# A change to a kernel

A Trainium2 kernel in raw Bass. Each change is traced through the code before it is run; then its result is given, and at the end why.

## The inputs

The reference program's inputs, by name, type and shape:

~~~text
x: float32 [8, 256, 128]
ctx_1024: float32 [8, 256, 128]
pos_BxS2: int32 [8, 256]
mask_Bx1xSxS2_ik1: int32 [8, 1, 256, 256]
mask_Bx1x1xS2_ff1: float32 [8, 1, 1, 256]
L0_attn_head_dim_mask: int32 [128]
L0_attn_w_q: float32 [128, 128]
L0_attn_w_k: float32 [128, 128]
L0_attn_w_v: float32 [128, 128]
L0_attn_w_o: float32 [128, 128]
L0_xattn_wq: float32 [128, 128]
L0_xattn_wk: float32 [128, 128]
L0_xattn_wv: float32 [128, 128]
L0_xattn_wo: float32 [128, 128]
L0_xattn_bq: float32 [128]
L0_xattn_bk: float32 [128]
L0_xattn_bv: float32 [128]
L0_xattn_bo: float32 [128]
L0_ffn_Wg: float32 [128, 8]
L0_ffn_W1: float32 [8, 128, 512]
L0_ffn_b1: float32 [8, 512]
L0_ffn_W2: float32 [8, 512, 128]
L0_ffn_b2: float32 [8, 128]
L1_attn_w_aq: float32 [128, 8, 128]
L1_attn_w_ak: float32 [128, 8, 128]
L1_attn_w_av: float32 [128, 8, 128]
L1_attn_w_ao: float32 [8, 128, 128]
L1_xattn_W_Q: float32 [128, 128]
L1_xattn_b_Q: float32 [128]
L1_xattn_W_K: float32 [128, 128]
L1_xattn_b_K: float32 [128]
L1_xattn_W_V: float32 [128, 128]
L1_xattn_b_V: float32 [128]
L1_xattn_W_O: float32 [128, 128]
L1_xattn_b_O: float32 [128]
L1_ffn_w_gate: int32 [384, 128]
L1_ffn_w_up: int32 [384, 128]
L1_ffn_w_down: int32 [128, 384]
L2_attn_W_in: float32 [128, 32]
L2_attn_b_in: float32 [32]
L2_attn_W_dt1: float32 [128, 64]
L2_attn_b_dt1: float32 [64]
L2_attn_W_dt2: float32 [64, 128]
L2_attn_b_dt2: float32 [128]
L2_attn_A: float32 [1, 1, 128, 16]
L2_attn_D: float32 [128]
L2_xattn_w_q: float32 [128, 128]
L2_xattn_b_q: float32 [128]
L2_xattn_w_k: float32 [128, 128]
L2_xattn_b_k: float32 [128]
L2_xattn_w_v: float32 [128, 128]
L2_xattn_b_v: float32 [128]
L2_xattn_w_o: float32 [128, 128]
L2_xattn_b_o: float32 [128]
L2_ffn_q_w: float32 [128, 128]
L2_ffn_q_b: float32 [128]
L2_ffn_k_w: float32 [128, 64]
L2_ffn_k_b: float32 [64]
L2_ffn_v_w: float32 [128, 64]
L2_ffn_v_b: float32 [64]
L2_ffn_o_w: float32 [128, 128]
L2_ffn_o_b: float32 [128]
L2_ffn_router_w: float32 [128, 8]
L2_ffn_router_b: float32 [8]
L2_ffn_w1: float32 [8, 128, 256]
L2_ffn_b1: float32 [8, 256]
L2_ffn_w2: float32 [8, 256, 128]
L2_ffn_b2: float32 [8, 128]
L3_attn_q_w: float32 [128, 128]
L3_attn_q_b: float32 [128]
L3_attn_k_w: float32 [128, 128]
L3_attn_k_b: float32 [128]
L3_attn_v_w: float32 [128, 128]
L3_attn_v_b: float32 [128]
L3_attn_out_w: float32 [128, 128]
L3_attn_out_b: float32 [128]
L3_attn_rel_emb: float32 [32, 16]
L3_attn_grep_w: float32 [8, 8]
L3_attn_grep_b: float32 [8]
L3_attn_grep_a: float32 [1, 16, 1, 1]
L3_xattn_Wq: float32 [128, 128]
L3_xattn_bq: float32 [128]
L3_xattn_Wk: float32 [128, 128]
L3_xattn_bk: float32 [128]
L3_xattn_Wv: float32 [128, 128]
L3_xattn_bv: float32 [128]
L3_xattn_Wo: float32 [128, 128]
L3_xattn_bo: float32 [128]
L3_ffn_w_gate: float32 [512, 128]
L3_ffn_w_up: float32 [512, 128]
L3_ffn_w_down: float32 [128, 512]
~~~

## The kernel

This version passes the check below. Parts that the changes do not touch are left out, as marked.

~~~python
from contextlib import ExitStack
import concourse.bass as bass
from concourse import mybir
F32 = mybir.dt.float32
BF16 = mybir.dt.bfloat16
F32R = mybir.dt.float32r
I32 = mybir.dt.int32
U32 = mybir.dt.uint32
ALU = mybir.AluOpType
ACT = mybir.ActivationFunctionType
AX = mybir.AxisListType
P = 128
B = 8
S = 256
D = 128
NT = B * S // P
BIG = 1.0e30
E = 8
CAPACITY = 256
# ... lines 20 to 28 left out
        self.bias, self.rope, self.causal, self.clip, self.keymask = bias, rope, causal, clip, keymask
# ... lines 30 to 142 left out
def weight_places():
# ... lines 144 to 149 left out
    place = {"const": 0}
# ... lines 151 to 155 left out
class Line:
    def __init__(self, eng, sem):
        self.eng, self.sem, self.n = eng, sem, 0
    def did(self, ins):
        ins.then_inc(self.sem, 1)
        self.n += 1
    def wait(self):
        self.eng.wait_ge(self.sem, self.n)
    def step(self, ins):
        self.did(ins)
        self.wait()
PAIRS = 8
# ... lines 168 to 209 left out
        each.update(xT_psum=1, xT=1)
    if n[-1] != "r":
        each.update(var=1, rstd=1)
# ... lines 213 to 219 left out
def due(g, offset, per=PAIRS):
    b, rest = divmod(g - offset, per)
# ... lines 222 to 236 left out
def decoder(nc, wpack, x_in, ctx_in, mask_in, kmask_in, pos_in, hdm_in, wint_in, out):
    ctx = ExitStack()
    with ctx:
# ... lines 240 to 242 left out
        def sem(name):
            if name not in sems:
                sems[name] = ctx.enter_context(nc.semaphore(name))
            return sems[name]
        W = sb("W", [P, WIDTH])
        x_tok = sb("x_tok", [P, NT, D])
# ... lines 249 to 251 left out
        QT = sb("QT", [P, 8, S])
# ... lines 253 to 272 left out
        onesb = sb("onesb", [P, P], BF16)
        onesf = sb("onesf", [P, P])
        tri = sb("tri", [P, P], BF16)
# ... lines 276 to 278 left out
        big = sb("big", [P, 8192])
# ... lines 280 to 296 left out
        slot_of = sb("slot_of", [P, 2, NT], I32)
        combT = sb("combT", [E, S])
        rt = sb("rt", [P, 6, NT, E])
        rts = sb("rts", [P, 6, NT])
        ohb = sb("ohb", [P, 2, NT, E], BF16)
# ... lines 302 to 310 left out
        PS = ctx.enter_context(nc.psum_tensor("PS", [P, 8, 512], F32))
# ... lines 312 to 315 left out
        x_done = sem("x_done")
        w_in = (sem("w_in_even"), sem("w_in_odd"), sem("w_in_const"))
        def loaded(g):
            if g == "const":
                return w_in[2], 16
            k = STAGES.index(g)
            return w_in[k % 2], 16 * sum(s in SPAN for s in STAGES[k % 2:k + 1:2])
        x_loaded, ctx_loaded, small_loaded = sem("x_loaded"), sem("ctx_loaded"), sem("small_loaded")
        consts, dve_consts = sem("consts"), sem("dve_consts")
# ... lines 325 to 331 left out
        def w(name, a=0, b=None, rows=P):
            at, n, g = COLS[name]
            at += PLACE[g] - SPAN[g][0]
            b = n if b is None else b
            return W[0:rows, at + a:at + b]
        ident = w("ident")
        mask_row = W[64:65, PLACE["const"] + COLS["mask_row"][0]:PLACE["const"] + COLS["mask_row"][0] + P]
        def tile2(i, b=None):
            return x_tok[:, bass.ds(2 * i, 2), :]
        base = {s: 8 * k + 1 for k, s in enumerate(STAGES)}
        last_x = 8 * len(STAGES) + 1
        def x_ready(n, b):
            return x_done, base[n] if n in ("L0a", "L3x") else base[n] - B + b + 1
        def chunk(what, t):
            if what in ("decay", "gain"):
                at = 1024 * (t % 4 + (4 if what == "gain" else 0))
                return big[:, at:at + 1024]
            return (QT if what == "x" else V)[:, :, :].rearrange("p a b -> p (a b)")[:, 1024 * (t % 2):1024 * (t % 2) + 1024]
        def ffn_xT(b):
            return QT[:, 6 + b % 2, :]
# ... lines 352 to 363 left out
        def row_scales(b):
            return rt[:, 0, b, 0:2], rt[:, 1, b, 0:2], rt[:, 2, b, 0:2]
# ... lines 366 to 395 left out
        fetched = big[:, 4096:8192].rearrange("p (k t d) -> p k t d", k=2, t=NT)
# ... lines 397 to 408 left out
        def place(m):
# ... lines 410 to 427 left out
        def _(sp):
            sp.dma_start(x_tok[:, :, :], x_in).then_inc(x_loaded, 16)
            def load(g):
                if g in SPAN:
                    a, b = SPAN[g]
                    sp.dma_start(W[:, PLACE[g]:PLACE[g] + b - a], wpack[:, a:b]).then_inc(loaded(g)[0], 16)
# ... lines 434 to 441 left out
            for k, s in enumerate(STAGES):
                if k + 1 < len(STAGES):
                    sp.wait_ge(x_done, base[s])
# ... lines 445 to 448 left out
                if s == "L0f":
                    by_slot = x_slots.rearrange("(c p) d -> p c d", p=P)
                    sp.wait_ge(sem("L0f_scattered"), 16 * 2 * NT)
                    for k, (a, b) in enumerate(((0, 4), (4, 16))):
                        sp.dma_start(big[:, a * P:b * P].rearrange("p (c d) -> p c d", d=D), by_slot[:, a:b, :])\
                          .then_inc(sem(f"L0f_in{k}"), 16)
                    for e in range(E):
                        sp.wait_ge(sem("L0f_copied"), y_copied(e))
                        sp.dma_start(y_slots[CAPACITY * e:CAPACITY * (e + 1), :].rearrange("(j p) d -> p j d", p=P),
# ... lines 458 to 464 left out
            sp.wait_ge(x_done, last_x - 2)
            sp.dma_start(out[:, 0:12, :], x_tok[:, 0:12, :]).then_inc(out_sent, 16)
            sp.wait_ge(x_done, last_x)
            sp.dma_start(out[:, 12:16, :], x_tok[:, 12:16, :]).then_inc(out_sent, 16)
            sp.wait_ge(out_sent, 32)
        @block.gpsimd
        def _(pool):
# ... lines 472 to 481 stand in the diff
                nc.gpsimd.memset(causalT[:, :], 0.0).then_inc(consts, 1)
                pool.wait_ge(consts, EARLY + 3)
                nc.gpsimd.affine_select(out=SEL[:, :, :], in_=SEL[:, :, :], compare_op=ALU.not_equal, fill=1.0,
                                        base=0, pattern=[[-1, 16], [0, P]], channel_multiplier=1).then_inc(consts, 1)
                pool.wait_ge(consts, EARLY + 4)
                nc.gpsimd.affine_select(out=causal[:, :, :], in_=causal[:, :, :], compare_op=ALU.is_ge, fill=-BIG,
                                        base=0, pattern=[[128, 2], [-1, S]], channel_multiplier=1).then_inc(consts, 1)
                pool.wait_ge(consts, EARLY + 5)
                nc.gpsimd.affine_select(out=causalT[:, :], in_=causalT[:, :], compare_op=ALU.is_ge, fill=-BIG,
                                        base=0, pattern=[[1, P]], channel_multiplier=-1).then_inc(consts, 1)
# ... lines 492 to 494 left out
            def turned_stage(a):
# ... lines 496 to 498 left out
                def skip(i):
                    pool.wait_ge(sem("t_xb"), at("t_xb", i - 1)) if i >= 2 else None
                    if a.pool_tail and i >= 2:
                        pool.wait_ge(x_done, base[n] + i - 1)
                    elif a.tail and i >= 2:
                        pool.wait_ge(sem("t_y_read"), at("t_y_read", i - 1))
                    pool.wait_ge(*x_ready(n, i))
# ... lines 506 to 509 left out
                def residual(b):
                    pool.wait_ge(sem("t_y_read"), at("t_y_read", b + 1))
                    pool.wait_ge(sem("t_xb"), at("t_xb", b + 1))
                    if b:
                        pool.wait_ge(x_done, base[n] + b)
                    nc.gpsimd.tensor_tensor(res[:, :, :], resb[:, :, :], XB[:, b % 2, :, :], ALU.add).then_inc(sem("t_sum"), 1)
                def normalise(b):
# ... lines 517 to 520 left out
                    ins.then_inc(x_done, 1)
# ... lines 522 to 528 left out
                pool.wait_ge(*loaded(n))
# ... lines 530 to 564 left out
            def wide_stage(a):
# ... lines 566 to 574 left out
                def rotate(u):
                    pool.wait_ge(sem("w_swap"), at("w_swap", u + 1))
                    nc.gpsimd.tensor_tensor(RTW[:, u % 4, 1, :], QT[:, u % 4, :], w(f"{n}_sink"), ALU.mult).then_inc(sem("w_turned_k"), 1)
# ... lines 578 to 581 left out
                pool.wait_ge(*loaded(n))
# ... lines 583 to 589 left out
            def L2a():
# ... lines 591 to 596 left out
                def root(b):
                    pool.wait_ge(sem("var"), before(n, "var") + b + 1)
                    if b:
                        pool.wait_ge(x_done, base[n] + b)
# ... lines 601 to 608 left out
            def twice(i):
                if i >= 2:
                    pool.wait_ge(sem("L2f_first"), i - 1)
                pool.wait_ge(*x_ready("L2f", i))
                nc.gpsimd.tensor_scalar(XB[:, i % 2, :, :], x_tok[:, 2 * i:2 * i + 2, :], 2.0, None, ALU.mult)\
# ... lines 614 to 620 left out
            def L0f():
                n = "L0f"
                def fetch(i):
                    if i >= 3:
                        pool.wait_ge(sem(f"{n}_combined"), i - 2)
                    for t in (2 * i, 2 * i + 1):
                        for k in range(2):
                            nc.gpsimd.indirect_dma_start(fetched[:, k, t, :], None, y_slots,
# ... lines 629 to 638 stand in the diff
                pool.wait_ge(sem(f"{n}_stored"), 16 * E)
                for i in range(B + 2):
                    if i < B:
                        fetch(i)
                    if i >= 2:
                        inverse_root(n, i - 2)
            def L1f():
                n = "L1f"
                for b in range(B):
                    inverse_root(n, b)
                    pool.wait_ge(sem("rstd"), before(n, "rstd") + b + 1)
                    for j in range(2):
                        ins = nc.gpsimd.tensor_scalar(x_tok[:, 2 * b + j, :], res[:, j, :], mv[:, j, 0:1], rstd[:, j:j + 1],
                                                      ALU.subtract, ALU.mult)
                    ins.then_inc(x_done, 1)
            def L3a():
                n = "L3a"
                pool.wait_ge(*loaded(n))
                pool.wait_ge(x_done, base[n])
                nc.gpsimd.tensor_tensor(On[:, :, :].rearrange("p a (b d) -> p (a b) d", b=8), x_tok[:, :, :],
                                        w(f"{n}_bo").unsqueeze(1).broadcast_to([P, NT, D]), ALU.add).then_inc(sem(f"{n}_xb"), 1)
# ... lines 660 to 670 left out
            def L3f():
                n = "L3f"
                def subtract(b):
# ... lines 674 to 679 left out
                def normalise(b):
# ... lines 681 to 685 left out
                    ins.then_inc(x_done, 1)
# ... lines 687 to 710 left out
        def _(pe):
            pe.wait_ge(*loaded("const"))
            pe.wait_ge(dve_consts, 1)
            def wide_stage(a):
# ... lines 715 to 717 left out
                def fold():
                    pe.wait_ge(*loaded(n))
# ... lines 720 to 727 left out
                def turn_x(b):
                    pe.wait_ge(*x_ready(n, b))
                    if b == 0:
                        if a.causal:
                            pe.wait_ge(consts, CONSTS)
# ... lines 733 to 822 left out
            def turned_stage(a):
# ... lines 824 to 842 left out
                def turn_x(b):
                    if b == 0:
                        pe.wait_ge(*loaded(n))
                        pe.wait_ge(ctx_loaded, 16)
                        y_taken()
                    pe.wait_ge(*x_ready(n, b))
# ... lines 849 to 856 left out
                def spread_angles(b):
                    if b == 0:
                        pe.wait_ge(*loaded(n))
# ... lines 860 to 965 left out
                def scores(gm, ge):
# ... lines 967 to 975 left out
                    if e and ge >= LATE_PAIRS:
                        pe.wait_ge(sem("t_max"), at("t_max", PAIRS * B))
# ... lines 978 to 1022 left out
                def values(T):
                    b, t = T // 4, T % 4
                    pe.wait_ge(sem("t_probs"), at("t_probs", (4 if a.clip else 2) * (T + 1)))
# ... lines 1026 to 1042 left out
                def turn_outputs(b, part):
                    if part == 0:
                        pe.wait_ge(sem("t_outputs"), at("t_outputs", 4 // G * (b + 1)))
                        pe.wait_ge(sem("t_stack"), at("t_stack", min(4 * (b + 2) + (1 if a.clip else 3), 4 * B)))
# ... lines 1047 to 1079 left out
                for g in range(first_step(a), last_step(a)):
# ... lines 1081 to 1085 left out
                    def outputs_of(part):
                        if (b := due(g, a.out_at + part - a.clip)) is not None:
# ... lines 1088 to 1103 left out
                    if a.clip:
                        outputs_of(1)
                        turns_of_outputs()
                        units_of()
                        if (b := due(g, X_AT)) is not None:
                            turn_x(b)
                        if (b := due(g, CAP_AT)) is not None:
# ... lines 1111 to 1116 stand in the diff
                            turn_shift((g - 3) // 2)
                        units_of()
                        outputs_of(0)
                    else:
                        outputs_of(1)
                        turns_of_outputs()
# ... lines 1123 to 1128 left out
                    if not a.clip:
                        if g < 0:
                            stream_on(MAXB[0], 4 * (g % 2))
                        elif n == "L3x" and g == 0:
                            pe.wait_ge(sem("L3f_wsum"), 1)
                            nc.tensor.matmul(PS[:, OUTB, 0:3], onesf[:, :], rts[:, 4, 0:3], start=True, stop=True)\
                              .then_inc(sem("L3f_wmean_psum"), 1)
                        elif g < PAIRS:
                            if n == "L3x":
                                pe.wait_ge(sem("L3f_wmean"), 1)
                            if n != "L3x" or g >= 3:
                                stream_on(OUTB, 4)
                        elif g >= PAIRS * B:
# ... lines 1142 to 1171 stand in the diff
                        pe.wait_ge(sem(f"{n}_copied"), x_copied(e - 2))
                    for j in range(2):
                        mm = nc.tensor.transpose(PS[:, (2, 6)[e % 2], j * P:(j + 1) * P], slot_x(e)[:, j, :], ident)
                    mm.then_inc(sem(f"{n}_xe_psum"), 1)
                def first_layer(e):
                    pe.wait_ge(sem(f"{n}_copied"), x_copied(e))
# ... lines 1178 to 1183 left out
                def second_layer(e):
# ... lines 1185 to 1188 left out
                    for j in range(2):
                        for c in range(4):
                            nc.tensor.matmul(PS[:, bank, j * P:(j + 1) * P], QT[:, hidden(e, c), j * P:(j + 1) * P],
# ... lines 1192 to 1195 left out
                pe.wait_ge(consts, CONSTS)
# ... lines 1197 to 1205 left out
            def L2f():
# ... lines 1207 to 1212 left out
                mm.then_inc(sem(f"{n}_lg_psum"), 1)
# ... lines 1214 to 1255 left out
            def scan_turn_x(b):
                pe.wait_ge(*x_ready("L2a", b))
                if b == 0:
                    pe.wait_ge(*loaded("L2a"))
# ... lines 1260 to 1276 left out
            def L1f():
                n = "L1f"
                GATE, UP, XTB = 0, 2, 4
                def turn(b):
                    pe.wait_ge(x_done, base[n] - B + b + 1)
# ... lines 1282 to 1379 left out
            def L3a():
# ... lines 1381 to 1440 left out
                pe.wait_ge(*loaded(n))
                pe.wait_ge(x_done, base[n])
# ... lines 1443 to 1520 left out
        def _(act):
# ... lines 1522 to 1525 left out
            def wide_stage(a):
# ... lines 1527 to 1529 left out
                def scale_output():
                    act.wait_ge(*loaded(n))
# ... lines 1532 to 1542 left out
                def copy_x(b):
                    act.wait_ge(sem("t_xT_psum"), at("t_xT_psum", b + 1))
                    nc.scalar.copy(OT[:, b, :], PS[:, XVB, 0:S]).then_inc(sem("t_xT"), 1)
# ... lines 1546 to 1575 left out
                def copy_pt(u):
# ... lines 1577 to 1580 left out
                    nc.scalar.copy(PTW[:, u % 4, 0:cols], PS[:, PTB[u % 2], 0:cols]).then_inc(sem("w_pt"), 1)
# ... lines 1582 to 1597 left out
            def turned_stage(a):
# ... lines 1599 to 1609 left out
                def outputs(T):
# ... lines 1611 to 1616 left out
                    nc.scalar.copy(OT[:, 4 + 2 * (b % 2) + t // a.shared, :], PS[:, OUTB, 0:S]).then_inc(sem("t_outputs"), 1)
# ... lines 1618 to 1627 left out
                def copy_cap(b):
                    act.wait_ge(sem("t_cap_psum"), at("t_cap_psum", b + 1))
                    if b >= 2:
                        act.wait_ge(sem("t_clipped"), at("t_clipped", PAIRS * (b - 1)))
                    nc.scalar.copy(capT[:, b % 2, :], PS[:, SHB, :]).then_inc(sem("t_capT"), 1)
                def copy_x(b):
# ... lines 1634 to 1640 left out
                    nc.scalar.copy(xT[:, :], PS[:, SHB, 0:S]).then_inc(sem("t_xT"), 1)
                def copy_rot(b):
# ... lines 1643 to 1645 left out
                    nc.scalar.copy(ROT, PS[:, SHB, :]).then_inc(sem("t_rot"), 1)
                def high(b, k):
                    x, t0 = "qk"[k % 2], 2 * (k // 2)
                    if b >= 2:
                        act.wait_ge(sem("t_turned"), at("t_turned", PAIRS * (b - 2) + 4 * (k // 2 + 1)))
# ... lines 1651 to 1657 left out
                def copy_on(b):
# ... lines 1659 to 1661 left out
                    nc.scalar.copy(xs[0:rows, :, :].rearrange("p j c -> p (j c)"), PS[0:rows, SHB, 0:S]).then_inc(sem("t_oT"), 1)
                def copy_y(b):
# ... lines 1664 to 1666 left out
                    nc.scalar.copy(resb[:, :, :].rearrange("p j c -> p (j c)"), PS[:, SHB, 0:S]).then_inc(sem("t_y_read"), 1)
# ... lines 1668 to 1671 left out
                act.wait_ge(*loaded(n))
                act.wait_ge(sem("t_ready"), TURNED.index(n) + 1)
                for g in range(first_step(a), last_step(a)):
# ... lines 1675 to 1679 left out
                    else:
# ... lines 1681 to 1683 left out
                        if 0 <= g - a.lag < PAIRS * B:
# ... lines 1685 to 1691 left out
                    if a.clip:
                        for u in range(4):
                            if (b := due(g, a.unit_at[u] + 1)) is not None:
                                high(b, u)
                    if (b := due(g, a.ot_at)) is not None:
                        copy_on(b)
                    if not a.tail and (b := due(g, a.y_at)) is not None:
                        add_bias(b)
                    if a.pool_tail and (b := due(g, a.y_at)) is not None:
# ... lines 1701 to 1712 stand in the diff
                    act.wait_ge(sem(f"{n}_h_psum"), e + 1)
                    if e >= 2:
                        act.wait_ge(sem(f"{n}_ye"), e - 1)
                    for c in range(4):
                        ins = nc.scalar.activation(QT[:, hidden(e, c), :],
                                                   PS[:, (GA, GB)[e % 2] + c // 2, (c % 2) * S:(c % 2 + 1) * S],
                                                   ACT.Gelu_apprx_tanh, bias=w(f"{n}_b1", 4 * e + c, 4 * e + c + 1))
                    ins.then_inc(sem(f"{n}_h"), 1)
            def L2f():
                n = "L2f"
                turned_stage(ATTNS[n])
                def gelu(k):
# ... lines 1725 to 1728 left out
                    for c in range(2):
                        ins = nc.scalar.activation(QT[:, 2 * (k % 4) + c, :], PS[:, k % 4, c * S:(c + 1) * S], ACT.Gelu,
                                                   bias=w(f"{n}_b1", 2 * e + c, 2 * e + c + 1))
                    ins.then_inc(sem(f"{n}_h"), 1)
                act.wait_ge(sem("logits_shifted"), {"L0f": 1, "L2f": 2}[n])
                nc.scalar.activation(rt[:, 1, :, :], rt[:, 0, :, :], ACT.Exp).then_inc(sem("logits_exp"), 1)
                for k in range(B * E):
                    gelu(k)
                    if k % E == 4:
# ... lines 1738 to 1740 left out
                        nc.scalar.copy(combT[:, :], PS[0:E, 7, 0:S]).then_inc(sem(f"{n}_combT"), 1)
            def scan_turned_x(b):
# ... lines 1743 to 1745 left out
                nc.scalar.copy(xN(b), PS[:, 7, 0:S]).then_inc(sem("L2a_x"), 1)
            def scan_projected(b):
# ... lines 1748 to 1750 left out
                else:
                    act.wait_ge(*loaded("L2a"))
# ... lines 1753 to 1764 left out
            def L1f():
                n = "L1f"
                for b in range(B):
# ... lines 1768 to 1770 left out
                    nc.scalar.activation(QT[:, 0:3, :], halves_of(0), ACT.Silu).then_inc(sem(f"{n}_silu"), 1)
# ... lines 1772 to 1777 left out
            def L2a():
# ... lines 1779 to 1790 left out
                def scaled(t):
# ... lines 1792 to 1802 left out
                act.wait_ge(*loaded(n))
# ... lines 1804 to 1818 left out
            def L3a():
                n = "L3a"
                act.wait_ge(*loaded(n))
                def copy_x(c):
                    act.wait_ge(sem(f"{n}_front_psum"), c + 1)
                    nc.scalar.copy(QT[:, 2 * c:2 * c + 2, :].rearrange("p a b -> p (a b)"), PS[:, c, :]).then_inc(sem(f"{n}_front"), 1)
# ... lines 1825 to 1849 left out
                for g in range(4):
                    act.wait_ge(sem(f"{n}_shift"), g + 1)
                    for k in range(4):
                        ins = nc.scalar.activation(group_tiles(x_tok, g)[:, k, :], group_sum(g)[:, k, :], ACT.Identity,
                                                   bias=group_small(g, 44, 4)[:, k:k + 1], scale=group_small(g, 40, 4)[:, k:k + 1])
                        if k % 2:
                            ins.then_inc(x_done, 1)
            def L3f():
                n = "L3f"
                def copy_n(b):
                    act.wait_ge(sem(f"{n}_nT_psum"), b + 1)
                    nc.scalar.copy(n_turned(b)[:, 0:S], PS[:, 6, :].bitcast(BF16)[:, 0:S]).then_inc(sem(f"{n}_nT"), 1)
                def silu(b):
                    for j in range(2):
# ... lines 1864 to 1866 left out
                        nc.scalar.activation(h_of(QT, b, j), PS[:, 2 * j, :], ACT.Silu,
                                             scale=rts[:, 2, 2 * b + j:2 * b + j + 1]).then_inc(sem(f"{n}_silu"), 1)
# ... lines 1869 to 1892 left out
        def _(dve):
            dve.wait_ge(small_loaded, 96)
            dve.wait_ge(*loaded("const"))
            line = Line(dve, sem("t_dve"))
            nc.vector.tensor_copy(identb[:, :], ident).then_inc(dve_consts, 1)
            nc.vector.tensor_copy(hdm[:, :], hdm_i[:, :]).then_inc(dve_consts, 1)
            dve.wait_ge(x_loaded, 16)
            nc.vector.memset(veps[:, :], 0.0).then_inc(x_done, 1)
# ... lines 1901 to 1903 left out
            def moments(ch, bo, res=res):
# ... lines 1905 to 1909 left out
                ch.wait()
# ... lines 1911 to 1913 left out
                ch.wait()
                nc.vector.tensor_scalar(veps[:, :], mv[:, :, 1], 1e-5, None, ALU.add).then_inc(sem("var"), 1)
            def normalise(s, i, ch, res=res):
                dve.wait_ge(sem("rstd"), before(s, "rstd") + i + 1)
                for j in range(2):
# ... lines 1919 to 1923 left out
                    else:
                        ch.wait()
                        ins.then_inc(x_done, 1)
            def scalings(n):
                dve.wait_ge(*loaded(n))
                for k, x in enumerate("qk"):
                    line.did(nc.vector.tensor_scalar(NB[:, k, :], w(f"{n}_b{x}"), w(f"nlo_{x}"), None, ALU.mult))
                line.wait()
                dve.sem_inc(sem("t_ready"), 1)
            def wide_stage(a):
# ... lines 1934 to 1956 left out
                def inverse(u):
                    dve.wait_ge(sem("t_probs"), at("t_probs", u + 1))
                    nc.vector.reciprocal(rsum[:, u % 16, :], sums[:, u % 16, :]).then_inc(sem("w_inverse"), 1)
                def residual(b):
                    dve.wait_ge(sem("t_values"), at("t_values", H * (b + 1)))
                    nc.vector.tensor_tensor((res, resb)[b % 2][:, :, :], both(PS[:, YB, 0:S]),
                                            x_tok[:, 2 * b:2 * b + 2, :], ALU.add).then_inc(sem("t_y_read"), 1)
                dve.wait_ge(*loaded(n))
                for s in range(W_X_AT, H * B + W_LAST):
# ... lines 1966 to 1977 left out
                    if (b := due(s, H - 1 + W_Y_AT, H)) is not None:
                        dve.wait_ge(sem("t_y_read"), at("t_y_read", b + 1))
                        if b:
                            dve.wait_ge(x_done, base[n] + b)
                        moments(line, None, (res, resb)[b % 2])
            def turned_stage(a):
# ... lines 1984 to 1995 left out
                def shift(T):
# ... lines 1997 to 2003 left out
                    nc.vector.tensor_tensor(lo, m, hi, ALU.subtract).then_inc(sem("t_shift"), 1)
# ... lines 2005 to 2024 left out
                def clip(g):
                    dve.wait_ge(sem("t_turned"), at("t_turned", g + 1))
                    if g % PAIRS == 0:
                        dve.wait_ge(sem("t_capT"), at("t_capT", g // PAIRS + 1))
# ... lines 2029 to 2107 left out
                if n == "L3x":
                    scalings(n)
                    dve.wait_ge(x_done, base[n])
                for g in range(first_step(a), last_step(a)):
# ... lines 2112 to 2144 left out
                    if a.pool_tail:
                        if (b := due(g, a.y_at + 1)) is not None:
                            dve.wait_ge(sem("t_sum"), at("t_sum", b + 1))
                            if b:
                                dve.wait_ge(x_done, base[n] + b)
# ... lines 2150 to 2191 left out
            def top2(T, ch, count=None):
                def r(k):
                    return rt[:, k, 0:T, :]
                def c(k):
                    return rts[:, k, 0:T]
                def wide(k):
                    return c(k).unsqueeze(2).broadcast_to([P, T, E])
                ch.step(nc.vector.tensor_reduce(c(0), r(1), AX.X, ALU.add))
                ch.step(nc.vector.reciprocal(c(1), c(0)))
                ch.step(nc.vector.tensor_tensor(r(1), r(1), wide(1), ALU.mult))
                for k in range(2):
                    ch.step(nc.vector.tensor_reduce(c(2 + k), r(1), AX.X, ALU.max))
                    ch.step(nc.vector.tensor_tensor(r(4), r(1), wide(2 + k), ALU.is_equal))
                    ch.step(nc.vector.tensor_tensor(r(4), r(4), w("w8").unsqueeze(1).broadcast_to([P, T, E]), ALU.mult))
                    ch.step(nc.vector.tensor_reduce(c(4), r(4), AX.X, ALU.max))
                    ch.step(nc.vector.tensor_tensor(r(2 + k), r(4), wide(4), ALU.is_equal))
                    if k == 0:
                        ch.step(nc.vector.scalar_tensor_tensor(r(1), r(2), -2.0, r(1), ALU.mult, ALU.add))
            def shares(T, ch, eps):
                def c(k):
                    return rts[:, k, 0:T]
                ch.step(nc.vector.tensor_tensor(c(4), c(2), c(3), ALU.add))
                ch.step(nc.vector.tensor_scalar(c(4), c(4), eps, None, ALU.add))
                ch.step(nc.vector.reciprocal(c(5), c(4)))
                for k in (2, 3):
                    ch.did(nc.vector.tensor_tensor(c(k), c(k), c(5), ALU.mult))
                ch.wait()
            def weigh(T, ch, eps, dst, sig):
                shares(T, ch, eps)
                for k in (2, 3):
                    ch.did(nc.vector.tensor_tensor(rt[:, k, 0:T, :], rt[:, k, 0:T, :],
                                                   rts[:, k, 0:T].unsqueeze(2).broadcast_to([P, T, E]), ALU.mult))
                ch.wait()
# ... lines 2225 to 2280 stand in the diff
                        dve.wait_ge(sem(f"{n}_h_psum"), e - 1)
                    nc.vector.tensor_copy(slot_xT(e), PS[:, (2, 6)[e % 2], 0:S]).then_inc(sem(f"{n}_copied"), 1)
                def copy_y(e):
                    dve.wait_ge(sem(f"{n}_ye"), e + 1)
                    nc.vector.tensor_copy(slot_y(e), PS[:, (5, 7)[e % 2], 0:S]).then_inc(sem(f"{n}_copied"), 1)
# ... lines 2286 to 2291 left out
                def combine(i):
                    r = (res, resb)[i % 2]
                    dve.wait_ge(sem(f"{n}_fetched{i % 3}"), 64 * (i // 3 + 1))
                    for j in range(2):
                        line.did(nc.vector.scalar_tensor_tensor(r[:, j, :], fetched[:, 0, 2 * i + j, :], rts[:, 2, 2 * i + j:2 * i + j + 1],
                                                                x_tok[:, 2 * i + j, :], ALU.mult, ALU.add))
                    line.wait()
                    for j in range(2):
                        ins = nc.vector.scalar_tensor_tensor(r[:, j, :], fetched[:, 1, 2 * i + j, :], rts[:, 3, 2 * i + j:2 * i + j + 1],
# ... lines 2301 to 2309 left out
            def L2f():
                n = "L2f"
                turned_stage(ATTNS[n])
                dve.wait_ge(sem(f"{n}_lg_psum"), 1)
# ... lines 2314 to 2316 left out
                nc.vector.tensor_tensor(rt[:, 0, :, :], rt[:, 0, :, :], rts[:, 0, :].unsqueeze(2).broadcast_to([P, NT, E]),
                                        ALU.subtract).then_inc(sem("logits_shifted"), 1)
                dve.wait_ge(sem("logits_exp"), {"L0f": 1, "L2f": 2}[n])
                top2(NT, line)
                weigh(NT, line, 1e-8, comb[:, :, :], sem("t_dve"))
                line.n += 1
                line.wait()
# ... lines 2324 to 2380 left out
            def scan_constants():
                dve.wait_ge(*loaded("L2a"))
# ... lines 2383 to 2395 left out
            def scan_states():
                for i in range(16):
                    line.did(nc.vector.tensor_scalar(by_state[:, i, :], ident, negmax[:, i, 1:2], None, ALU.mult))
                line.wait()
            def L1f():
# ... lines 2401 to 2406 left out
                def product(b):
# ... lines 2408 to 2411 left out
                    nc.vector.tensor_tensor(QT[:, 3:6, :], QT[:, 0:3, :], halves_of(2), ALU.mult).then_inc(sem(f"{n}_h"), 1)
                def residual(b):
                    dve.wait_ge(sem("y"), before(n, "y") + b + 1)
                    dve.wait_ge(x_done, base[n] + b)
# ... lines 2416 to 2435 left out
            def L2a():
# ... lines 2437 to 2455 left out
                def residual(b):
                    dve.wait_ge(sem(f"{n}_summed"), 4 * (b + 1))
                    dve.wait_ge(x_done, base[n] + b)
                    nc.vector.tensor_tensor(res[:, :, :], both(PS[:, 6, 0:S]), x_tok[:, 2 * b:2 * b + 2, :], ALU.add)\
                      .then_inc(sem(f"{n}_y_read"), 1)
                def deviations(b):
# ... lines 2462 to 2464 left out
                    line.wait()
# ... lines 2466 to 2468 left out
                def norm(b):
# ... lines 2470 to 2473 left out
                    ins.then_inc(x_done, 1)
# ... lines 2475 to 2497 left out
            def L3a():
                n = "L3a"
                def prepare():
# ... lines 2501 to 2508 left out
                    line.wait()
# ... lines 2510 to 2553 left out
                def deviations(g):
# ... lines 2555 to 2563 left out
                    line.wait()
                    for k in range(4):
                        line.did(nc.vector.bn_aggr(group_small(g, 24 + 2 * k, 2), group_small(g, 6 * k, 6)))
                    line.wait()
# ... lines 2568 to 2574 left out
                dve.wait_ge(*loaded(n))
                dve.wait_ge(x_done, base[n])
# ... lines 2577 to 2596 left out
            def L3f_weight_sums():
                dve.wait_ge(*loaded("L3f"))
# ... lines 2599 to 2602 left out
                line.wait()
# ... lines 2604 to 2620 left out
            def L3f_quantise(first, last):
                dve.wait_ge(x_done, base["L3f"] - B + last // 2)
# ... lines 2623 to 2634 left out
            def L3f():
                n = "L3f"
                def gated(b):
                    for j in range(2):
                        dve.wait_ge(sem(f"{n}_silu"), 2 * b + j + 1)
                        nc.vector.scalar_tensor_tensor(h_of(QT, b, j), PS[:, 2 * j + 1, :], rts[:, 3, 2 * b + j:2 * b + j + 1],
                                                       h_of(QT, b, j), ALU.mult, ALU.mult).then_inc(sem(f"{n}_up"), 1)
# ... lines 2642 to 2655 left out
                def residual(b):
                    dve.wait_ge(sem("y"), before(n, "y") + b + 1)
                    dve.wait_ge(x_done, base[n] + max(b - 1, 0))
# ... lines 2659 to 2662 left out
                    line.wait()
                    dve.wait_ge(x_done, base[n] + b)
# ... lines 2665 to 2853 left out
~~~

## The check

Each version is built for the chip and then run in the instruction-level simulator with its race detector on. The run must end, and the outputs must be finite and agree with the reference within bounds. A version can fail by a data race, a semaphore race, a deadlock, NaN or inf, wrong values, a read of memory that it has not written, or a refusal by the build. The simulator fills memory that was never written with NaN and refuses most reads of bytes that still belong to an earlier tile.

## Change 1, to the kernel above

~~~diff
--- before.py
+++ after.py
@@ -472,10 +472,10 @@
             nc.gpsimd.memset(mhalf[:, :], -0.5).then_inc(consts, 1)
             nc.gpsimd.memset(onesb[:, :], 1.0).then_inc(consts, 1)
             nc.gpsimd.memset(onesf[:, :], 1.0).then_inc(consts, 1)
-            nc.gpsimd.memset(tri[:, :], 1.0).then_inc(consts, 1)
+            nc.gpsimd.memset(tri[:, :], -1.0).then_inc(consts, 1)
             pool.wait_ge(consts, 4)
             nc.gpsimd.affine_select(out=tri[:, :], in_=tri[:, :], compare_op=ALU.is_ge, fill=0.0,
-                                    base=0, pattern=[[1, P]], channel_multiplier=-1).then_inc(consts, 1)
+                                    base=-1, pattern=[[-1, P]], channel_multiplier=1).then_inc(consts, 1)
             def later_consts():
                 nc.gpsimd.memset(SEL[:, :, :], 0.0).then_inc(consts, 1)
                 nc.gpsimd.memset(causal[:, :, :], 0.0).then_inc(consts, 1)
@@ -629,10 +629,10 @@
                                                          bass.IndirectOffsetOnAxis(slot_of[:, k, t:t + 1], 0),
                                                          bounds_check=E * CAPACITY - 1, oob_is_err=False)\
                               .then_inc(sem(f"{n}_fetched{i % 3}"), 16)
-                pool.wait_ge(sem(f"{n}_slots"), 2)
                 pool.wait_ge(sem(f"{n}_cleared"), 16)
-                for t in range(NT):
-                    for k in range(2):
+                for k in range(2):
+                    pool.wait_ge(sem(f"{n}_slots"), 2 * k + 2)
+                    for t in range(NT):
                         nc.gpsimd.indirect_dma_start(x_slots, bass.IndirectOffsetOnAxis(slot_of[:, k, t:t + 1], 0),
                                                      x_tok[:, t, :], None, bounds_check=E * CAPACITY - 1, oob_is_err=False)\
                           .then_inc(sem(f"{n}_scattered"), 16)
@@ -1111,6 +1111,13 @@
                             turn_cap(b)
                         if g % 2 and 0 <= (g - a.values_at) // 2 < 4 * B:
                             values((g - a.values_at) // 2)
+                        if g == PAIRS * B + 2:
+                            logit_turns(0, 4)
+                        elif g == PAIRS * B + 4:
+                            logit_turns(4, 8)
+                            logit_turns(8, 12)
+                        elif g == PAIRS * B + 6:
+                            logit_turns(12, 14)
                         outputs_of(0)
                     elif g % 2:
                         if 0 <= (g - 3) // 2 < 4 * B:
@@ -1142,30 +1149,36 @@
                             stream_on(XB_BANK, 3)
                 if not a.clip and n != "L3x":
                     stream_on(XB_BANK, 10)
+            def logit_turns(a, b):
+                pe.wait_ge(*x_ready("L0f", (b - 1) // 2))
+                for t in range(a, b):
+                    mm = nc.tensor.transpose(PS[:, t // 4, (t % 4) * P:(t % 4 + 1) * P], x_tok[:, t, :], ident)
+                mm.then_inc(sem("L0f_lg_psum"), 1)
+            def logits(a, b):
+                pe.wait_ge(*loaded("L0f"))
+                pe.wait_ge(sem("L0f_lg"), {4: 1, 8: 2, 12: 3, 14: 4, 16: 5}[b])
+                for t in range(a, b):
+                    mm = nc.tensor.matmul(PS[:, 4, t * E:(t + 1) * E], QT[:, t // 2, (t % 2) * P:(t % 2 + 1) * P],
+                                          w("L0f_wg"), start=True, stop=True)
+                if b == NT:
+                    mm.then_inc(sem("L0f_lg_psum"), 1)
             def L0f():
                 n = "L0f"
-                pe.wait_ge(*loaded(n))
-                pe.wait_ge(x_done, base[n])
-                for c in range(4):
-                    for k in range(4):
-                        mm = nc.tensor.transpose(PS[:, c, k * P:(k + 1) * P], x_tok[:, 4 * c + k, :], ident)
-                    mm.then_inc(sem(f"{n}_lg_psum"), 1)
-                for c in range(4):
-                    pe.wait_ge(sem(f"{n}_lg"), c + 1)
-                    for k in range(4):
-                        t = 4 * c + k
-                        mm = nc.tensor.matmul(PS[:, 4, t * E:(t + 1) * E], QT[:, t // 2, (t % 2) * P:(t % 2 + 1) * P],
-                                              w(f"{n}_wg"), start=True, stop=True)
-                mm.then_inc(sem(f"{n}_lg_psum"), 1)
-                pe.wait_ge(sem(f"{n}_slots"), 1)
+                logit_turns(2 * B - 2, 2 * B)
+                logits(0, 4)
+                logits(4, 8)
+                logits(8, 12)
+                logits(12, 14)
+                logits(14, 16)
                 for k in range(2):
+                    pe.wait_ge(sem(f"{n}_slots"), 2 * k + 1)
                     if k == 0:
                         pe.wait_ge(consts, EARLY)
                     nc.tensor.matmul(PS[:, 0, k * P:(k + 1) * P], tri[:, :],
                                      ohb[:, k, :, :].rearrange("p t e -> p (t e)"), start=True, stop=True)
-                    mm = nc.tensor.matmul(PS[:, 1, k * P:(k + 1) * P], onesb[:, :],
-                                          ohb[:, k, :, :].rearrange("p t e -> p (t e)"), start=True, stop=True)
-                mm.then_inc(sem(f"{n}_counts"), 1)
+                    nc.tensor.matmul(PS[:, 1, k * P:(k + 1) * P], onesb[:, :],
+                                     ohb[:, k, :, :].rearrange("p t e -> p (t e)"), start=True, stop=True)\
+                      .then_inc(sem(f"{n}_counts"), 1)
                 def turn_slots(e):
                     pe.wait_ge(sem(f"{n}_in{0 if e < 2 else 1}"), 16)
                     if e >= 2:
@@ -1701,12 +1714,20 @@
                         copy_y(b)
                     if a.clip and 0 <= g - 1 < PAIRS * B:
                         clip_exponentials(g - 1, 1)
+                    if a.clip and g == PAIRS * B + 3:
+                        logit_copy(0, 4, 1)
+                    elif a.clip and g == PAIRS * B + 5:
+                        logit_copy(4, 8, 2)
+                        logit_copy(8, 12, 3)
+            def logit_copy(a, b, nth):
+                act.wait_ge(sem("L0f_lg_psum"), nth)
+                nc.scalar.copy(QT[:, a // 2:b // 2, :].rearrange("p a b -> p (a b)"), PS[:, a // 4, a % 4 * P:(a % 4 + b - a) * P])\
+                  .then_inc(sem("L0f_lg"), 1)
             def L0f():
                 n = "L0f"
                 act.wait_ge(*loaded(n))
-                for c in range(4):
-                    act.wait_ge(sem(f"{n}_lg_psum"), c + 1)
-                    nc.scalar.copy(QT[:, 2 * c:2 * c + 2, :].rearrange("p a b -> p (a b)"), PS[:, c, :]).then_inc(sem(f"{n}_lg"), 1)
+                logit_copy(12, 14, 4)
+                logit_copy(14, 16, 5)
                 act.wait_ge(sem("logits_shifted"), {"L0f": 1, "L2f": 2}[n])
                 nc.scalar.activation(rt[:, 1, :, :], rt[:, 0, :, :], ACT.Exp).then_inc(sem("logits_exp"), 1)
                 for e in range(E):
@@ -2225,56 +2246,69 @@
                 nc.vector.tensor_tensor(dst, rt[:, 2, 0:T, :], rt[:, 3, 0:T, :], ALU.add).then_inc(sig, 1)
             def L0f():
                 n = "L0f"
-                dve.wait_ge(x_done, base[n])
-                dve.wait_ge(*loaded(n))
-                line.did(nc.vector.memset(fetched[:, :, :, :], 0.0))
                 ch = line
                 logits = PS[:, 4, 0:NT * E].rearrange("p (t e) -> p t e", t=NT)
-                dve.wait_ge(sem(f"{n}_lg_psum"), 5)
+                w8 = w("w8").unsqueeze(1).broadcast_to([P, NT, E])
+                found, rest, prob, scaled = (rt[:, k, :, :] for k in (5, 2, 1, 3))
+                kept, place, row8 = (rt[:, 4, k:k + 4, :].rearrange("p a b -> p (a b)").rearrange("p (k t) -> p k t", k=2)
+                                     for k in (0, 4, 8))
+                cnt, pre = big[:, 0:128], big[:, 128:256]
+                pos = big[:, 256:384].rearrange("p (t e) -> p t e", t=NT)
+                keep_on, full = big[:, 384:512], big[:, 512:520].unsqueeze(2)
+                def by_expert(t):
+                    return t.rearrange("p (e t) -> p e t", e=E)
+                def by_tile(t):
+                    return t.rearrange("p (e t) -> p t e", e=E)
+                def wide(t):
+                    return t.unsqueeze(2).broadcast_to([P, NT, E])
+                def choose(k, of):
+                    ch.step(nc.vector.tensor_tensor(found, of, wide(rts[:, k, :]), ALU.is_equal))
+                    ch.step(nc.vector.tensor_tensor(found, found, w8, ALU.mult))
+                    ch.step(nc.vector.tensor_reduce(row8[:, k, :], found, AX.X, ALU.max))
+                    nc.vector.tensor_tensor(ohb[:, k, :, :], found, wide(row8[:, k, :]), ALU.is_equal)\
+                      .then_inc(sem(f"{n}_slots"), 1)
+                def slots(k):
+                    dve.wait_ge(sem(f"{n}_counts"), k + 1)
+                    ch.step(nc.vector.tensor_copy(by_expert(cnt), PS[:, 1, k * P:(k + 1) * P].rearrange("p (t e) -> p e t", e=E)))
+                    if k:
+                        ch.step(nc.vector.tensor_tensor(by_expert(cnt)[:, :, 0:1], by_expert(cnt)[:, :, 0:1], full, ALU.add))
+                    ch.step(nc.vector.tensor_tensor_scan(pre, keep_on, cnt, 0.0, ALU.mult, ALU.add))
+                    ch.step(nc.vector.tensor_tensor(pos, PS[:, 0, k * P:(k + 1) * P].rearrange("p (t e) -> p t e", e=E),
+                                                    by_tile(pre), ALU.add))
+                    ch.step(nc.vector.tensor_tensor(pos, pos, ohb[:, k, :, :], ALU.mult))
+                    ch.step(nc.vector.tensor_reduce(place[:, k, :], pos, AX.X, ALU.add))
+                    ch.step(nc.vector.tensor_scalar(kept[:, k, :], place[:, k, :], float(CAPACITY), None, ALU.is_le))
+                    ch.step(nc.vector.scalar_tensor_tensor(place[:, k, :], row8[:, k, :], -float(CAPACITY), place[:, k, :],
+                                                           ALU.mult, ALU.add))
+                    ch.step(nc.vector.scalar_tensor_tensor(place[:, k, :], kept[:, k, :], -2.0 * E * CAPACITY, place[:, k, :],
+                                                           ALU.mult, ALU.add))
+                    nc.vector.tensor_scalar(slot_of[:, k, :], place[:, k, :], float(E * CAPACITY - 1 + 2 * E * CAPACITY), None,
+                                            ALU.add).then_inc(sem(f"{n}_slots"), 1)
+                line.did(nc.vector.memset(keep_on, 1.0))
+                line.wait()
+                line.did(nc.vector.memset(by_expert(keep_on)[:, :, 0:1], 0.0))
+                dve.wait_ge(sem(f"{n}_lg_psum"), 6)
                 ch.step(nc.vector.tensor_reduce(rts[:, 0, :], logits, AX.X, ALU.max))
-                nc.vector.tensor_tensor(rt[:, 0, :, :], logits, rts[:, 0, :].unsqueeze(2).broadcast_to([P, NT, E]),
-                                        ALU.subtract).then_inc(sem("logits_shifted"), 1)
+                choose(0, logits)
+                nc.vector.tensor_tensor(rt[:, 0, :, :], logits, wide(rts[:, 0, :]), ALU.subtract)\
+                  .then_inc(sem("logits_shifted"), 1)
+                dve.wait_ge(sem(f"{n}_slots"), 1)
+                ch.step(nc.vector.scalar_tensor_tensor(rest, ohb[:, 0, :, :], -BIG, logits, ALU.mult, ALU.add))
+                ch.step(nc.vector.tensor_reduce(rts[:, 1, :], rest, AX.X, ALU.max))
+                slots(0)
+                choose(1, rest)
                 dve.wait_ge(sem("logits_exp"), {"L0f": 1, "L2f": 2}[n])
-                top2(NT, ch)
-                nc.vector.tensor_copy(ohb[:, :, :, :], rt[:, 2:4, :, :]).then_inc(sem(f"{n}_slots"), 1)
-                dve.wait_ge(sem(f"{n}_counts"), 1)
-                cnt = big[:, 0:256].rearrange("p (k t e) -> p k t e", k=2, t=NT)
-                pre = big[:, 256:512].rearrange("p (k t e) -> p k t e", k=2, t=NT)
-                ch.step(nc.vector.tensor_copy(big[:, 0:256], PS[:, 1, 0:256]))
-                a, b = cnt, pre
-                for d in (1, 2, 4, 8):
-                    ch.did(nc.vector.tensor_copy(b[:, :, 0:d, :], a[:, :, 0:d, :]))
-                    for k in range(2):
-                        ch.did(nc.vector.tensor_tensor(b[:, k, d:NT, :], a[:, k, d:NT, :], a[:, k, 0:NT - d, :], ALU.add))
-                    ch.wait()
-                    a, b = b, a
-                ch.step(nc.vector.tensor_scalar(big[:, 512:520], a[:, 0, NT - 1, :], float(CAPACITY), None, ALU.min))
-                pos = big[:, 768:1024].rearrange("p (k t e) -> p k t e", k=2, t=NT)
-                ch.did(nc.vector.tensor_copy(big[:, 768:1024], PS[:, 0, 0:256]))
-                ch.wait()
+                ch.did(nc.vector.tensor_scalar(full[:, :, 0], by_expert(pre)[:, :, NT - 1], float(CAPACITY), None, ALU.min))
+                ch.step(nc.vector.tensor_reduce(rts[:, 0, :], prob, AX.X, ALU.add))
+                slots(1)
+                ch.step(nc.vector.reciprocal(rts[:, 1, :], rts[:, 0, :]))
+                ch.step(nc.vector.tensor_tensor(prob, prob, wide(rts[:, 1, :]), ALU.mult))
                 for k in range(2):
-                    ch.did(nc.vector.tensor_tensor(pos[:, k, 1:NT, :], pos[:, k, 1:NT, :], a[:, k, 0:NT - 1, :], ALU.add))
-                ch.wait()
-                ch.step(nc.vector.tensor_tensor(pos[:, 1, :, :], pos[:, 1, :, :],
-                                                big[:, 512:520].unsqueeze(1).broadcast_to([P, NT, E]), ALU.add))
-                kept = big[:, 1024:1280].rearrange("p (k t e) -> p k t e", k=2, t=NT)
-                first_of = w("w8").unsqueeze(1).broadcast_to([P, NT, E])
-                one_hot = rt[:, 2:4, :, :]
-                ch.step(nc.vector.tensor_scalar(big[:, 1024:1280], big[:, 768:1024], float(CAPACITY), None, ALU.is_le))
-                for k in range(2):
-                    ch.did(nc.vector.scalar_tensor_tensor(pos[:, k, :, :], first_of, -float(CAPACITY), pos[:, k, :, :],
-                                                          ALU.mult, ALU.add))
-                ch.wait()
-                ch.did(nc.vector.tensor_tensor(kept, kept, one_hot, ALU.mult))
-                ch.step(nc.vector.tensor_tensor(pos, pos, one_hot, ALU.mult))
-                keep_of, place_of = rt[:, 4, 0:4, :].rearrange("p a b -> p (a b)"), rt[:, 4, 4:8, :].rearrange("p a b -> p (a b)")
-                ch.did(nc.vector.tensor_reduce(keep_of.rearrange("p (k t) -> p k t", k=2), kept, AX.X, ALU.add))
-                ch.step(nc.vector.tensor_reduce(place_of.rearrange("p (k t) -> p k t", k=2), pos, AX.X, ALU.add))
-                ch.step(nc.vector.scalar_tensor_tensor(place_of, keep_of, -2.0 * E * CAPACITY, place_of, ALU.mult, ALU.add))
-                ch.step(nc.vector.tensor_scalar(place_of, place_of, float(E * CAPACITY - 1 + 2 * E * CAPACITY), None, ALU.add))
-                nc.vector.tensor_copy(slot_of[:, :, :].rearrange("p k t -> p (k t)"), place_of).then_inc(sem(f"{n}_slots"), 1)
+                    ch.step(nc.vector.tensor_tensor(scaled, prob, ohb[:, k, :, :], ALU.mult))
+                    ch.step(nc.vector.tensor_reduce(rts[:, 2 + k, :], scaled, AX.X, ALU.add))
                 shares(NT, ch, 1e-9)
-                ch.step(nc.vector.tensor_tensor(rts[:, 2:4, :], rts[:, 2:4, :], keep_of.rearrange("p (k t) -> p k t", k=2), ALU.mult))
+                ch.step(nc.vector.tensor_tensor(rts[:, 2:4, :], rts[:, 2:4, :], kept, ALU.mult))
+                line.did(nc.vector.memset(fetched[:, :, :, :], 0.0))
                 def copy_x(e):
                     dve.wait_ge(sem(f"{n}_xe_psum"), e + 1)
                     if e >= 2:
~~~

### Trace

1. Hunks in order.
 - Pool constants: `tri` becomes -1 where p > i.
 - Pool L0f: the scatter is split by k and waits on `L0f_slots` at 2 and 4.
 - PE turned stage: `logit_turns` at g = 66, 68 and 70, banks 0 to 3, semaphore `L0f_lg_psum`.
 - PE L0f: `logits` into bank 4, then counts per k into banks 0 and 1.
 - ACT: `logit_copy` from banks 0 to 3 to `QT`, semaphore `L0f_lg`.
 - DVE L0f: router rewritten over `rt`, `rts`, `ohb`, `big[:, 0:520]`, `slot_of`. The wait on `x_done` goes, and the `fetched` memset moves to the end.

2. Does the new `tri` give the same place? The select keeps -1 where -1 + p - i >= 0, which is p > i. The matmul then gives minus the number of later tokens of the tile with that expert. `pre` comes from `tensor_tensor_scan` and includes the whole current tile. Inclusive total minus later tokens is the inclusive rank that the old code formed from an inclusive `tri` plus the earlier tiles. Tile 0, token 127: 0 + cnt[0], correct. Any other reader of `tri` would be in omitted lines.

3. The scan: `keep_on` is 1 except at t = 0 of each expert, so state = keep_on * state + cnt restarts at 0, 16, ..., 112 of the 128 columns. `cnt` is laid out (e t) from a PSUM view (t e). `by_tile(pre)` turns it back. For k = 1, `full` [P,8,1] is added at t = 0 and carries through the expert. It is written from `pre[:, :, 15]` with a minimum of 256 by `ch.did`, and the following `ch.step` waits for it. The same amount was formerly added to every tile.

4. Slot number: expert 0 with weight 8, rank 1 gives 1 - 2048 - 4096 + 6143 = 0. Rank 257 is not kept: 257 - 2048 + 6143 = 4352, above 2047, so bounds checking drops it. All are exact integers in fp32, and the int32 output is exact. Values agree, assuming w8 falls from 8 to 1, as the unchanged formula also needs.

5. Router overlays: `found` is rt 5, `rest` rt 2, `scaled` rt 3, and `kept`, `place`, `row8` are rt 4 rows 0:4, 4:8, 8:12, all disjoint, 32 values each. `choose(0)` leaves the `ohb` write with only a slots increment. `dve.wait_ge(sem(f"{n}_slots"), 1)` precedes its read by `rest`. For k = 1 the `ohb` read comes after `counts` >= 2, which PE posts only after slots >= 3. `prob` is read after `logits_exp`. `rts[:, 0, :]` is overwritten after that same wait, so `logits_shifted` has read it. Each DVE instruction has at most one PSUM tensor (`logits`, or bank 0 with `pre`), and all start at partition 0.

6. Semaphore `L0f_slots`: DVE alone posts choose(0)=1, slots(0)=2, choose(1)=3, slots(1)=4. PE waits 1 and 3, Pool 2 and 4. No wait can be met by another increment. Cycle check: PE at 3 needs DVE past slots(0), which needs `counts` 1, posted by PE before it waits for 3. It closes.

7. Banks 0 and 1 for counts: PE writes k = 1 only after slots >= 3, when both PSUM reads of slots(0) have been stepped. PE writes k = 0 after slots >= 1, itself after `lg_psum` 6, hence after every copy (`L0f_lg` 5). No overlap of engines there.

8. `big`: SP overwrites 0:2048 only after 512 scatter counts, hence after slots 4, when `cnt`, `pre`, `full` and `keep_on` are finished. The memset of `fetched` is followed on DVE by the copies whose chain reaches `L0f_stored`, and the vector queue is strict FIFO. The early `keep_on` memset no longer waits for x_done. The previous stage's users of `big[:, 384:512]` are in omitted lines.

9. `logit_turns` readiness: (0,4) waits batch 1, (4,8) batch 3, (8,12) batch 5, (12,14) batch 6, (14,16) batch 7, each the last batch of its tiles. Increments 1 to 5, then logits gives 6. ACT waits 1 to 5 and DVE 6. Counts match. Whether batch 6 is reachable before PE step 70, and whether the loop reaches 70, depends on omitted offsets.

10. Are banks 0, 1, 2 free at g = 66 and 68? Their users and the value of `values_at` are left out; nothing can be claimed. ACT's write of QT follows PE's increment, so earlier PE reads of QT are complete in order.

11. Bank 3 is now filled in two parts. `logit_turns(12, 14)` writes columns 0:256 and posts `lg_psum` 4. ACT, at the head of L0f, executes `logit_copy(12, 14, 4)`, reading `PS[:, 3, 0:256]`. PE, at the head of its L0f, executes `logit_turns(2 * B - 2, 2 * B)`, writing `PS[:, 3, 256:512]`. What holds PE until ACT has read?

12. The only wait in that call is `pe.wait_ge(*x_ready("L0f", (b - 1) // 2))`, with b = 16: x_done at base. PE's wait for `L0f_lg` 4 is in `logits(12, 14)`, issued after the transposes. The x_done for batch 7 depends on ACT's output copies of that batch, which stand before `logit_copy(12, 14, 4)` in ACT's order, not on the copy itself. ACT may be held by `act.wait_ge(*loaded(n))` while x_done arrives, and then the ACT read and PE write meet in bank 3, on all quadrants.

13. Disjoint columns do not help: the Trainium skill's PSUM page states that a TensorE write and a ScalarE read in one bank and quadrant collide even at different columns, and asks for semaphores by bank. The old code filled all of bank c before the copy and never wrote it again before the logits ended, so this exposure is new. The likely timing separates them, since batch 7 still needs its moments and normalisation after ACT's last copy. A checker working on byte overlap or on actual time might not object.

14. Weighing: arithmetic, slots counting, and buffer reuse in the router close. The printed fault is the unordered pair on bank 3. Banks 0 to 2 at g = 66 and 68 add the same kind of risk unseen, and a hang from the offsets is less likely. The forecast is a PSUM conflict reported as a race, with real doubt because the usual timing keeps the two apart.

Verdict before the run: it fails with a data race (chance of passing: 44 in 100).

### Result

The version failed with a data race.

~~~text
PsumBankConflict: PSUM bank conflict (core 0): PE WRITE(PS) and the earlier Activation READ(PS) both use PSUM bank 3, partitions 0-31, and nothing orders them: the earlier instruction is Activation instruction #273 and engine PE is only synchronized with Activation instructions through #272.
Prior Instruction I-14279 : ACT TensorCopy wait:S[L0f_lg_psum]>=4 out=[dt.float32@QT_set+1536:[[2048, 128], [1, 256]]] in=[dt.float32@PS_set+1536:[[4096, 128], [1, 256]]]  update:S[L0f_lg]++1
Current Instruction I-3127 :  PE Matmult wait:S[x_done]>=17 out=[dt.float32@PS_set+1792:[[4096, 128], [1, 128]]] in=[dt.float32@W_set:[[13977, 128], [1, 128]], dt.float32@x_tok_set+1792:[[2048, 128], [1, 128]]] start_tensor_calc=True stop_tensor_calc=True is_transpose=True tile_size=(128, 128) tile_position=(0, 0) 
~~~

## Trying a fix

Steps 11 to 13 found this fault: PE I-3127 waits only for `x_done` 17 and writes bank 3 from 1792, while ACT I-14279, reading from 1536, posts `L0f_lg` 4. PE must wait for that before `logit_turns(2 * B - 2, 2 * B)`; no other printed copy has its bank refilled before PE waits.

~~~diff
--- before.py
+++ after.py
@@ -1165,4 +1165,5 @@
             def L0f():
                 n = "L0f"
+                pe.wait_ge(sem("L0f_lg"), 4)
                 logit_turns(2 * B - 2, 2 * B)
                 logits(0, 4)
~~~

The fourth `L0f_lg` increment belongs to the ACT copy of columns 0:256, so the wait orders both transposes after that read. ACT needs only `lg_psum` 4, which PE posts in the previous stage, and the stage's weights, so no cycle forms. The increment to 5 follows the new wait. No count changes. The remaining risk is a hidden fault in the rewritten router, chiefly the early `keep_on` memset in `big`. Chance of passing: 83 in 100.

The patched version passed the check.

The pass bears out the cause; the patched version was not run on a chip. The added wait orders both late transposes after ACT's read and cures the fault. It gives up their overlap with that copy, and also holds them behind ACT's `act.wait_ge(*loaded(n))`. "no other printed copy has its bank refilled before PE waits" goes too far: copies such as those out of `SHB` have writers in left-out lines. The feared `keep_on` memset raised nothing.

## Why change 1 failed

The rule is that a bank within a 32-partition quadrant, not a byte range, is the unit to order between two engines: the Trainium skill's PSUM page says that a TensorE write and a ScalarE read in one bank and quadrant collide even at disjoint columns, with wrong read data and an error. Before the change each bank was filled whole before its single copy. A chip would be harmed whenever the two overlap in time; how often they would was not measured.

The trace in hindsight. The forecast was right. Steps 11 and 12 decided it: they found the exact pair and PE's only wait, and the message confirms both.

Step 13's doubt, that a checker "might not object", is settled: it objects to missing order in a bank, whatever the columns or the usual timing.

Steps 8, 9 and 10 left doubts on omitted lines. The patched version keeps the `keep_on` memset, the offsets and banks 0 to 2 as the change has them, and the check accepts them. Step 12's idea of ACT held by `loaded(n)` is not a schedule that the message shows.

To carry over. When a change splits the filling of one PSUM bank into parts that are copied out separately, check that the writer of the later part waits for the other engine's read of the earlier part before it writes, even where the columns are disjoint, if the two accesses share a 32-partition quadrant. The same holds for any two accesses by different engines to one bank and quadrant.
